# A change to a kernel

A Trainium2 kernel in Tile. Each change is traced through the code before it is run; then its result is given, and at the end why.

## The inputs

From the reference program:

~~~python
kernel_name = 'mk_seq_postln_d1_jaxref_r2_db3043'
_drawn_inputs = setup_inputs
def setup_inputs(seed: int=0):
    np.random.seed(seed)
    _w = jnp.asarray
    def _L0_attn_setup():
        import jax, jax.numpy as jnp
        import numpy as np
        import math
        D_MODEL = 512
        NHEAD = 16
        M = 128
        D_K = D_MODEL // NHEAD
        EPS = 1e-06
        def create_orf(key, d_k, m):
            k1, k2 = jax.random.split(key)
            n_blocks = math.ceil(m / d_k)
            blocks = jax.random.normal(k1, (n_blocks, d_k, d_k), dtype=jnp.float32)
            q, _ = jnp.linalg.qr(blocks)
            scale = jnp.linalg.norm(jax.random.normal(k2, (m, d_k), dtype=jnp.float32), axis=1)
            return scale[:, None] * q.reshape(-1, d_k)[:m]
        def feature_map(x, orf):
            m, d_k = orf.shape
            proj = x @ orf.T / d_k ** 0.25
            norm = jnp.sum(x * x, axis=-1, keepdims=True) / (2.0 * math.sqrt(d_k))
            return (jnp.exp(proj - norm) + EPS) / math.sqrt(m)
        key = jax.random.key(seed)
        ks = jax.random.split(key, 10)
        s = 1.0 / math.sqrt(D_MODEL)
        inp = {'x': jax.random.normal(ks[0], (4, 2048, D_MODEL), dtype=jnp.float32)}
        names = ['q', 'k', 'v', 'o']
        for i, n in enumerate(names):
            inp[f'W{n}'] = jax.random.uniform(ks[1 + 2 * i], (D_MODEL, D_MODEL), dtype=jnp.float32, minval=-s, maxval=s)
            inp[f'b{n}'] = jax.random.uniform(ks[2 + 2 * i], (D_MODEL,), dtype=jnp.float32, minval=-s, maxval=s)
        inp['orf'] = create_orf(ks[9], D_K, M)
        return inp
    _L0_attn_in = _L0_attn_setup()
    def _L0_ffn_setup():
        import jax, jax.numpy as jnp
        import numpy as np
        EPS = 1e-05
        @jax.custom_vjp
        def ste_quantize(w):
            scale = jnp.maximum(jnp.mean(jnp.abs(w)), EPS)
            return jnp.clip(jnp.round(w / scale), -1.0, 1.0)
        def _ste_fwd(w):
            return (ste_quantize(w), None)
        def _ste_bwd(_, g):
            return (g,)
        ste_quantize.defvjp(_ste_fwd, _ste_bwd)
        key = jax.random.key(seed)
        k1, k2 = jax.random.split(key)
        x = jax.random.normal(k1, (8, 4096, 512), dtype=jnp.float32)
        weight = jax.random.normal(k2, (512, 512), dtype=jnp.float32) * 0.02
        return {'x': x, 'weight': weight}
    _L0_ffn_in = _L0_ffn_setup()
    _d = {'L0_attn_x': _L0_attn_in['x'], 'L0_attn_Wq': _L0_attn_in['Wq'], 'L0_attn_bq': _L0_attn_in['bq'], 'L0_attn_Wk': _L0_attn_in['Wk'], 'L0_attn_bk': _L0_attn_in['bk'], 'L0_attn_Wv': _L0_attn_in['Wv'], 'L0_attn_bv': _L0_attn_in['bv'], 'L0_attn_Wo': _L0_attn_in['Wo'], 'L0_attn_bo': _L0_attn_in['bo'], 'L0_attn_orf': _L0_attn_in['orf'], 'L0_ffn_weight': _L0_ffn_in['weight']}
    _x0 = _d['L0_attn_x']
    _d['L0_attn_x'] = jax.random.normal(jax.random.fold_in(jax.random.key(seed), 1), (8, 1024, 512), dtype=_x0.dtype)
    del _x0
    return _d
def setup_inputs(seed=0):
    import zlib
    import numpy as np
    out = dict(_drawn_inputs(seed))
    spreads = {}
    factors = {}
    for name, (base, spread) in spreads.items():
        noise = np.random.default_rng([zlib.crc32(name.encode()), seed]).standard_normal(out[name].shape)
        drawn = base * np.exp(spread * noise) if base else spread * noise
        out[name] = jnp.asarray(drawn.astype(out[name].dtype))
    for name, factor in factors.items():
        out[name] = (out[name] * factor).astype(out[name].dtype)
    return out
~~~

## The kernel

This version passes the check below.

~~~python
import bisect
import math
from contextlib import ExitStack
import concourse.bass as bass
import concourse.tile as tile
from concourse import mybir
from concourse._compat import with_exitstack
from concourse.masks import make_identity
F32 = mybir.dt.float32
F16 = mybir.dt.float16
AF = mybir.ActivationFunctionType
ALU = mybir.AluOpType
AX = mybir.AxisListType
PSUM = bass.MemoryType.PSUM
DRAM = bass.MemoryType.DRAM
P = 128
NB, L, D = 8, 1024, 512
NTOK = NB * L
H, DK, M = 16, 32, 128
TB = 512
NBLK = NTOK // TB
BPB = L // TB
NTT = TB // P
KT = D // P
HPT = P // DK
EPS_F = 1e-6
EPS_LN = 1e-5
EPS_Q = 1e-5
ORF_SCALE = float(DK) ** -0.25
NEG_NORM = -1.0 / (2.0 * math.sqrt(DK))
QK_SCALE = 2.0**8
QK_MAX = 2.0**15
NORM_SCALE = NEG_NORM / QK_SCALE**2
ORF_UP = 2.0**7
NORM_ROW = QK_SCALE * ORF_UP
NORM_LOW = 2.0**10
EXP_SCALE = 1.0 / NORM_ROW
X1_SCALE = 2.0**8
NF = 3 * DK + 2
SPLITTER = 2.0**23 + 1.0
TINY = 1e-30
XBUFS = 8
YBUFS = 5
EBUFS = 10
STAGING = {"k": "rb", "v": "esum", "q": "rb", "o": "xraw"}
class Order:
    def __init__(self):
        self.tensor, self.others = [], []
    def pe(self, place, length, fn, *args):
        step = {"place": place, "length": length, "fn": fn, "args": args, "n": len(self.tensor)}
        self.tensor.append(step)
        return step
    def gen(self, places, length, gen):
        places = list(places)
        for n, place in enumerate(places):
            if n == len(places) - 1:
                step = self.pe(place, length, lambda: [None for _ in gen])
            else:
                self.pe(place, length, lambda: next(gen, None))
        return step
    def at(self, place, fn, *args):
        self.others.append((None, place, len(self.others), fn, args))
    def after(self, step, delay, fn, *args):
        self.others.append((step, delay, len(self.others), fn, args))
    def emit(self):
        steps = sorted(self.tensor, key=lambda s: (s["place"], s["n"]))
        now, places, times = -1e9, [], []
        for s in steps:
            s["start"] = max(now, s["place"])
            s["end"] = now = s["start"] + s["length"]
            places.append(s["place"])
            times.append(s["start"])
        out = [(s["start"], 0, s["n"], s["fn"], s["args"]) for s in steps]
        for step, d, n, fn, args in self.others:
            if step is None:
                k = bisect.bisect_right(places, d) - 1
                time = d if k < 0 else max(d, times[k])
            else:
                time = step["end"] + d
            out.append((time, 1, n, fn, args))
        for _, _, _, fn, args in sorted(out, key=lambda s: s[:3]):
            fn(*args)
@with_exitstack
def tile_postln_layer(
    ctx: ExitStack,
    tc: tile.TileContext,
    x: bass.AP,
    xT: bass.AP,
    wqT: bass.AP,
    wkT: bass.AP,
    wvT: bass.AP,
    woT: bass.AP,
    bqT: bass.AP,
    bkT: bass.AP,
    bv: bass.AP,
    bo: bass.AP,
    orfT3: bass.AP,
    wfT: bass.AP,
    rows: bass.AP,
    pick: bass.AP,
    out: bass.AP,
):
    nc = tc.nc
    const = ctx.enter_context(tc.tile_pool(name="const", bufs=1))
    sb = ctx.enter_context(tc.tile_pool(name="sb", bufs=2))
    dram = ctx.enter_context(tc.tile_pool(name="dram", bufs=16, space=DRAM))
    pj = ctx.enter_context(tc.tile_pool(name="pj", bufs=6, space=PSUM))
    pacc = ctx.enter_context(tc.tile_pool(name="pacc", bufs=1, space=PSUM))
    def ctile(shape, dt, name):
        return const.tile(shape, dt, tag=name, name=name)
    def half(name):
        return sb.tile([P, TB], F32, tag="half", name=name, bufs=11)
    def block(tag, name):
        return sb.tile([P, KT, TB], F32, tag=tag, name=name, bufs=1)
    def small(shape, name, bufs=4):
        return sb.tile(shape, F32, tag="s" + "_".join(str(n) for n in [*shape, bufs]), name=name, bufs=bufs)
    ident = ctile([P, P], F32, "ident")
    make_identity(nc, ident)
    ones = ctile([P, P], F32, "ones")
    nc.gpsimd.memset(ones, 1.0)
    order = Order()
    class Largest:
        def __init__(self, name):
            self.name, self.parts = name, None
        def piece(self, kt, raw):
            if self.parts is None:
                self.parts = small([P, KT], f"amax_{self.name}", 8)
            nc.vector.tensor_reduce(self.parts[:, kt : kt + 1], raw, AX.X, ALU.max, apply_absolute_value=True)
        def whole(self, raw):
            self.parts = small([P, KT], f"amax_{self.name}", 8)
            nc.vector.tensor_reduce(self.parts, raw, AX.X, ALU.max, apply_absolute_value=True)
        def close(self):
            self.col = small([P, 1], f"acol_{self.name}", 24)
            nc.vector.tensor_reduce(self.col, self.parts, AX.X, ALU.max)
        def turn(self):
            ps = pj.tile([P, P], F32, tag="pj", name=f"amt_{self.name}")
            nc.tensor.matmul(ps[0:1, :], self.col, ident, start=True, stop=True)
            self.turned = ps
        def across(self):
            self.row = small([P, 1], f"arow_{self.name}", 24)
            nc.vector.tensor_reduce(self.row[0:1, :], self.turned[0:1, :], AX.X, ALU.max)
        def spread(self):
            self.all = pj.tile([P, 2], F32, tag="pj", name=f"ams_{self.name}")
            nc.tensor.matmul(self.all[:, 0:1], ones[0:1, :], self.row[0:1, :], start=True, stop=True)
        def keep(self, out):
            nc.vector.tensor_scalar_max(out, self.all[:, 0:1], TINY)
        def steps(self, place, gap=3.0):
            step = order.pe(place, 0.15, self.turn)
            order.after(step, 0.2, self.across)
            return order.pe(place + gap, 0.15, self.spread)
    def power_of_two(out, m, name):
        a = small([P, 1], f"pa_{name}", 24)
        nc.vector.tensor_scalar_mul(a, m, SPLITTER)
        b = small([P, 1], f"pb_{name}", 24)
        nc.vector.tensor_sub(b, a, m)
        nc.vector.tensor_sub(out, a, b)
    def scale_pair(up, down, m, name):
        p = small([P, 1], f"pp_{name}", 24)
        power_of_two(p, m, name)
        nc.vector.tensor_scalar_mul(down, p, 2.0**-14)
        nc.vector.reciprocal(up, down)
    xm = ctile([P, NBLK], F32, "xm")
    xup = ctile([P, NBLK], F32, "xup")
    xdown = ctile([P, NBLK], F32, "xdown")
    wm = ctile([P, 4], F32, "wm")
    wup = ctile([P, 4], F32, "wup")
    wdn = ctile([P, 4], F32, "wdn")
    vsum_w = ctile([P, 1], F32, "vsum_w")
    WHICH = {"k": 0, "v": 1, "q": 2, "o": 3}
    weights = {}
    class W:
        def __init__(self, src, which):
            self.src, self.which, self.c = src, which, slice(WHICH[which], WHICH[which] + 1)
            self.largest = Largest(f"w{which}")
        def load(self):
            self.raw = block(STAGING[self.which], f"wraw_{self.which}")
            nc.sync.dma_start(self.raw, self.src.rearrange("(k p) o -> p k o", p=P))
        def measure(self):
            self.largest.whole(self.raw)
            self.largest.close()
        def scale(self):
            c = self.c
            self.largest.keep(wm[:, c])
            scale_pair(wup[:, c], wdn[:, c], wm[:, c], f"w{self.which}")
            if self.which in "kq":
                nc.vector.tensor_scalar_mul(wdn[:, c], wdn[:, c], QK_SCALE)
        def tiles(self):
            self.h = ctile([P, KT, D], F16, f"wh_{self.which}")
            self.l = ctile([P, KT, D], F16, f"wl_{self.which}")
            weights[self.which] = self
        def high(self, kt):
            nc.scalar.activation(self.h[:, kt, :], self.raw[:, kt, :], AF.Copy, scale=wup[:, self.c])
        def low(self, kt):
            c, raw = self.c, self.raw[:, kt, :]
            nc.vector.scalar_tensor_tensor(
                self.l[:, kt, :], raw, wup[:, c], self.h[:, kt, :], op0=ALU.mult, op1=ALU.subtract
            )
        def total(self):
            ps = pj.tile([P, 2], F32, tag="pj", name=f"wtot_{self.which}")
            nc.tensor.matmul(ps[:, 0:1], ones, self.largest.col, start=True, stop=True)
            self.totals = ps
        def keep_total(self):
            nc.vector.tensor_copy(vsum_w, self.totals[:, 0:1])
    class X:
        def __init__(self, t):
            self.t, self.c = t, slice(t, t + 1)
            self.h, self.l = [], []
            self.down, self.bounds = {}, {}
            self.largest = Largest(f"x{t}")
        def load(self):
            t = self.t
            self.raw = block("xraw", f"xraw_{t}")
            nc.sync.dma_start(self.raw, xT.rearrange("(k p) n -> p k n", p=P)[:, :, t * TB : (t + 1) * TB])
        def measure(self):
            self.largest.whole(self.raw)
            self.largest.close()
        def scale(self):
            t, c = self.t, self.c
            self.largest.keep(xm[:, c])
            scale_pair(xup[:, c], xdown[:, c], xm[:, c], f"x{t}")
        def unscale(self, which):
            for w in which:
                d = small([P, 1], f"down_{w}_{self.t}", 24)
                nc.vector.tensor_mul(d, xdown[:, self.c], wdn[:, weights[w].c])
                self.down[w] = d
                if w in "kq":
                    up = small([P, 1], f"up_{w}_{self.t}", 24)
                    nc.vector.reciprocal(up, d)
                    bias = biases[w]
                    top = small([P, KT], f"top_{w}_{self.t}", 12)
                    nc.vector.tensor_scalar_mul(top, bias.top, up)
                    bottom = small([P, KT], f"bottom_{w}_{self.t}", 12)
                    nc.vector.tensor_scalar_mul(bottom, bias.bottom, up)
                    self.bounds[w] = top, bottom
        def high(self, kt):
            t, c = self.t, self.c
            xh = sb.tile([P, TB], F16, tag="xh", name=f"xh_{t}_{kt}", bufs=XBUFS)
            nc.scalar.activation(xh, self.raw[:, kt, :], AF.Copy, scale=xup[:, c])
            self.h.append(xh)
        def low(self, kt):
            t, c = self.t, self.c
            xl = sb.tile([P, TB], F16, tag="xl", name=f"xl_{t}_{kt}", bufs=XBUFS)
            nc.vector.scalar_tensor_tensor(
                xl, self.raw[:, kt, :], xup[:, c], self.h[kt], op0=ALU.mult, op1=ALU.subtract
            )
            self.l.append(xl)
    def project(w, xs, i, name):
        ps = pj.tile([P, TB], F32, tag="pj", name=name)
        c = slice(i * P, (i + 1) * P)
        n = 0
        for a, b in ((w.h, xs.h), (w.l, xs.h), (w.h, xs.l)):
            for kt in range(KT):
                nc.tensor.matmul(ps, a[:, kt, c], b[kt], start=(n == 0), stop=(n == 3 * KT - 1))
                n += 1
            if n < 3 * KT:
                yield
        return ps
    def token_product(ah, al, tt, w, name):
        c = slice(tt * P, (tt + 1) * P)
        ps = pj.tile([P, D], F32, tag="pj", name=name)
        n = 0
        for a, wt in ((ah, w.h), (ah, w.l), (al, w.h)):
            for kt in range(KT):
                nc.tensor.matmul(ps, a[kt][:, c], wt[:, kt, :], start=(n == 0), stop=(n == 3 * KT - 1))
                n += 1
            if n < 3 * KT:
                yield
        return ps
    ws = {which: W(src, which) for which, src in (("k", wkT), ("v", wvT), ("q", wqT), ("o", woT))}
    for w in ws.values():
        w.tiles()
    x0, w0 = X(0), ws["k"]
    w0.raw, x0.raw = block(STAGING["k"], "wraw_k"), block("xraw", "xraw_0")
    for kt in range(KT):
        nc.sync.dma_start(w0.raw[:, kt, :], wkT[kt * P : (kt + 1) * P, :])
        nc.scalar.dma_start(x0.raw[:, kt, :], xT[kt * P : (kt + 1) * P, 0:TB])
        w0.largest.piece(kt, w0.raw[:, kt, :])
        x0.largest.piece(kt, x0.raw[:, kt, :])
    class Bias:
        def __init__(self, src, which):
            self.b = ctile([P, KT], F32, f"b{which}_sb")
            self.top = ctile([P, KT], F32, f"b{which}_top")
            self.bottom = ctile([P, KT], F32, f"b{which}_bottom")
            nc.scalar.dma_start(self.b, src)
        def scale(self):
            nc.vector.tensor_scalar_mul(self.b, self.b, QK_SCALE)
            nc.vector.tensor_scalar(self.top, self.b, -1.0, QK_MAX, op0=ALU.mult, op1=ALU.add)
            nc.vector.tensor_scalar(self.bottom, self.b, -1.0, -QK_MAX, op0=ALU.mult, op1=ALU.add)
    bk = Bias(bkT, "k")
    bq = Bias(bqT, "q")
    biases = {"k": bk, "q": bq}
    bv_sb = ctile([P, D], F32, "bv_sb")
    nc.scalar.dma_start(bv_sb, bv.rearrange("(o d) -> o d", o=1).to_broadcast([P, D]))
    bo_sb = ctile([P, D], F32, "bo_sb")
    nc.scalar.dma_start(bo_sb, bo.rearrange("(o d) -> o d", o=1).to_broadcast([P, D]))
    row_sb = ctile([P, KT + 2], F32, "row_sb")
    nc.scalar.dma_start(row_sb, rows)
    sel = ctile([P, DK], F32, "sel")
    nc.gpsimd.memset(sel, 0.0)
    selv = sel.rearrange("p (a b) -> p a b", b=HPT)
    for j in range(HPT):
        nc.gpsimd.memset(selv[DK * j : DK * (j + 1), :, j], 1.0)
    neg_half = ctile([P, 1], F32, "neg_half")
    nc.gpsimd.memset(neg_half, -0.5)
    of = ctile([NF, M], F16, "of")
    setup = sb.tile([P, KT, M], F32, tag="rest", name="setup", bufs=2)
    o_raw, o_s, o_l, n_row = (setup[:, n, :] for n in range(4))
    feats = slice(0, 3 * DK)
    nc.scalar.dma_start(o_raw[feats], orfT3)
    def features():
        nc.vector.tensor_scalar(o_s[feats], o_raw[feats], ORF_SCALE, ORF_UP, op0=ALU.mult, op1=ALU.mult)
        nc.vector.tensor_copy(of[feats, :], o_s[feats])
        nc.vector.tensor_sub(o_l[feats], o_s[feats], of[feats, :])
        nc.vector.tensor_copy(of[2 * DK : 3 * DK, :], o_l[2 * DK : 3 * DK])
        nc.vector.memset(n_row[3 * DK : NF], NORM_ROW / NORM_LOW)
        nc.vector.memset(n_row[3 * DK : 3 * DK + 1], NORM_ROW)
        nc.vector.tensor_copy(of[3 * DK : NF, :], n_row[3 * DK : NF])
    skv_all = ctile([P, NB, KT], F32, "skv_all")
    sks_all = ctile([P, NB], F32, "sks_all")
    oup = ctile([P, NB], F32, "oup")
    odown = ctile([P, NB], F32, "odown")
    bv_max = ctile([P, 1], F32, "bv_max")
    class Ternary:
        def __init__(self):
            self.w = ctile([P, KT, D], F16, "tern")
            self.scale = ctile([P, 1], F32, "wscale")
            self.down = ctile([P, 1], F32, "wdown")
        def load(self):
            self.raw = block("rb", "wraw_f")
            nc.sync.dma_start(self.raw, wfT.rearrange("(k p) o -> p k o", p=P))
        def sums(self):
            self.sum = sb.tile([P, KT], F32, tag="wsum", name="wsum", bufs=1)
            nc.vector.tensor_reduce(self.sum, self.raw, AX.X, ALU.add, apply_absolute_value=True)
        def total(self):
            self.ps = pj.tile([P, KT], F32, tag="pj", name="tot_ps")
            nc.tensor.matmul(self.ps, ones, self.sum, start=True, stop=True)
        def scales(self):
            tot = sb.tile([P, 1], F32, tag="tot", name="tot", bufs=1)
            nc.vector.tensor_reduce(tot, self.ps, AX.X, ALU.add)
            nc.vector.tensor_scalar(self.scale, tot, 1.0 / (D * D), EPS_Q, op0=ALU.mult, op1=ALU.max)
            nc.vector.tensor_scalar_mul(self.down, self.scale, 1.0 / X1_SCALE)
            self.bounds = sb.tile([P, 2], F32, tag="hs", name="hs", bufs=1)
            nc.vector.tensor_scalar_mul(self.bounds[:, 0:1], self.scale, 0.5)
            nc.vector.tensor_scalar_mul(self.bounds[:, 1:2], self.scale, -0.5)
        def split(self, kt):
            lt = half(f"lt_{kt}")
            raw, hs = self.raw[:, kt, :], self.bounds
            nc.vector.tensor_scalar(lt, raw, hs[:, 1:2], None, op0=ALU.is_lt)
            nc.vector.scalar_tensor_tensor(self.w[:, kt, :], raw, hs[:, 0:1], lt, op0=ALU.is_gt, op1=ALU.subtract)
    tern = Ternary()
    class Stacked:
        def __init__(self, t, which, bias, xs):
            self.t, self.which, self.bias, self.xs = t, which, bias, xs
            self.ps, self.sqs, self.ds, self.st, self.part, self.rest = {}, {}, {}, {}, {}, {}
        def proj(self, i):
            self.ps[i] = yield from project(weights[self.which], self.xs, i, f"{self.which}_ps_{self.t}_{i}")
        def clamp(self, i):
            ps = self.ps[i]
            top, bottom = self.xs.bounds[self.which]
            nc.vector.tensor_scalar(ps, ps, top[:, i : i + 1], bottom[:, i : i + 1], op0=ALU.min, op1=ALU.max)
        def high(self, i):
            tag = f"{self.which}_{self.t}_{i}"
            part = sb.tile([P, 2, TB], F16, tag="part", name=f"part_{tag}", bufs=3)
            sq = sb.tile([P, TB], F32, tag="sq", name=f"sq_{tag}", bufs=4)
            b, down = self.bias.b[:, i : i + 1], self.xs.down[self.which]
            nc.scalar.activation(part[:, 1, :], self.ps[i], AF.Identity, bias=b, scale=down)
            nc.scalar.activation(sq, self.ps[i], AF.Square, bias=b, scale=down)
            self.part[i], self.sqs[i] = part, sq
        def remainder(self, i):
            self.rest[i] = sb.tile([P, TB], F32, tag="rest", name=f"rest_{self.which}_{self.t}_{i}", bufs=2)
            nc.vector.scalar_tensor_tensor(
                self.rest[i],
                self.ps[i],
                self.xs.down[self.which],
                self.part[i][:, 1, :],
                op0=ALU.mult,
                op1=ALU.subtract,
            )
        def low(self, i):
            nc.scalar.activation(
                self.part[i][:, 0, :], self.rest[i], AF.Identity, bias=self.bias.b[:, i : i + 1]
            )
        def spill(self, i, r):
            if i not in self.ds:
                self.ds[i] = dram.tile([2, DK, HPT, TB], F16, tag="ds", name=f"ds_{self.which}_{self.t}_{i}")
            nc.sync.dma_start(self.ds[i][r].rearrange("d j t -> j d t"), self.part[i][:, r, :])
        def project(self, i, places):
            step = gen(places, 0.87, self.proj(i))
            after(step, 0.3, self.clamp, i)
            after(step, 1.2, self.high, i)
            after(step, 3.0, self.remainder, i)
            after(step, 3.0, self.spill, i, 1)
            after(step, 4.2, self.low, i)
            after(step, 5.5, self.spill, i, 0)
        def norm(self):
            self.nps = pj.tile([P, TB], F32, tag="pj", name=f"n_ps_{self.which}_{self.t}")
            for i in range(KT):
                nc.tensor.matmul(self.nps[DK * i : DK * (i + 1), :], sel, self.sqs[i], start=True, stop=True)
        def norm_high(self):
            self.n2 = sb.tile([P, 2, TB], F16, tag="n", name=f"n_{self.which}_{self.t}", bufs=1)
            nc.scalar.mul(self.n2[:, 0, :], self.nps, NORM_SCALE)
        def norm_rest(self):
            self.nr = half(f"nr_{self.which}_{self.t}")
            nc.vector.scalar_tensor_tensor(
                self.nr, self.nps, NORM_SCALE, self.n2[:, 0, :], op0=ALU.mult, op1=ALU.subtract
            )
        def norm_low(self):
            nc.scalar.mul(self.n2[:, 1, :], self.nr, NORM_LOW)
        def norm_store(self):
            self.dn = dram.tile([P, 2, TB], F16, tag="dn", name=f"dn_{self.which}_{self.t}", bufs=3)
            nc.sync.dma_start(self.dn, self.n2)
        def norms(self, place):
            step = pe(place, 0.6, self.norm)
            after(step, 0.3, self.norm_high)
            after(step, 1.8, self.norm_rest)
            after(step, 3.0, self.norm_low)
            after(step, 4.0, self.norm_store)
        def stack(self, i):
            st = sb.tile([P, HPT, TB], F16, tag="st", name=f"st_{self.which}_{self.t}_{i}", bufs=5)
            ds = self.ds[i].rearrange("r d j t -> (r d) j t")
            nc.sync.dma_start(st[0 : 2 * DK], ds)
            nc.sync.dma_start(st[2 * DK : 3 * DK], ds[DK : 2 * DK])
            self.st[i] = st
        def stack_norm(self, i):
            nc.sync.dma_start(
                self.st[i][3 * DK : NF], self.dn[DK * i : DK * i + HPT].rearrange("j r t -> r j t")
            )
    class KBlock(Stacked):
        def __init__(self, t, xs):
            super().__init__(t, "k", bk, xs)
            self.b, self.half = divmod(t, BPB)
            self.vps, self.vs, self.eps, self.es = {}, {}, {}, {}
        def v(self, tt):
            self.vps[tt] = yield from token_product(
                self.xs.h, self.xs.l, tt, weights["v"], f"v_ps_{self.t}_{tt}"
            )
        def v_bias(self, tt):
            self.vs[tt] = half(f"v_{self.t}_{tt}")
            nc.vector.scalar_tensor_tensor(
                self.vs[tt], self.vps[tt], self.xs.down["v"], bv_sb, op0=ALU.mult, op1=ALU.add
            )
        def v_sum(self, tt, sums):
            vs = self.vs
            if self.half == 0 and tt == 0:
                return
            if self.half == 0 and tt == 1:
                sums["v"] = sb.tile([P, D], F32, tag="vsum", name=f"vsum_{self.b}", bufs=1)
                nc.gpsimd.tensor_tensor(sums["v"], vs[0], vs[1], op=ALU.add)
            else:
                nc.gpsimd.tensor_tensor(sums["v"], sums["v"], vs[tt], op=ALU.add)
        def values(self, tt, places, sums):
            step = gen(places, 0.87, self.v(tt))
            after(step, 0.3, self.v_bias, tt)
            after(step, 1.3, self.v_sum, tt, sums)
        def product(self, i, tt):
            c = slice(tt * P, (tt + 1) * P)
            ps = pj.tile([P, HPT, M], F32, tag="pj", name=f"kf_ps_{self.t}_{i}_{tt}")
            for j in range(HPT):
                nc.tensor.matmul(ps[:, j, :], self.st[i][0:NF, j, c], of, start=True, stop=True)
            self.eps[i, tt] = ps
        def exp(self, i, tt):
            e = sb.tile([P, HPT, M], F32, tag="e", name=f"e_{self.t}_{i}_{tt}", bufs=EBUFS)
            nc.scalar.activation(e, self.eps[i, tt], AF.Exp, scale=EXP_SCALE)
            self.es[i, tt] = e
        def e_sum(self, i, tt, sums):
            if self.half == 0 and i == 0 and tt == 1:
                sums["e"] = block("esum", f"esum_{self.b}")
            if self.half == 0 and tt == 0:
                return
            es = sums["e"][:, i, :]
            before = es
            if self.half == 0 and tt == 1:
                before = self.es[i, 0].rearrange("p j m -> p (j m)")
            nc.gpsimd.tensor_tensor(es, before, self.es[i, tt].rearrange("p j m -> p (j m)"), op=ALU.add)
        def feature(self, i, tt, place, sums):
            step = pe(place, 0.23, self.product, i, tt)
            after(step, 0.3, self.exp, i, tt)
            after(step, 1.3, self.e_sum, i, tt, sums)
        def kv(self, i, sums):
            b = self.b
            if self.half == 0 and i == 0:
                sums["kvt"] = pacc.tile([P, D], F32, tag="kvt", name=f"kvt_ps_{b}")
            for tt in range(NTT):
                first = self.half == 0 and tt == 0
                last = self.half == BPB - 1 and tt == NTT - 1
                e = self.es[i, tt]
                for j in range(HPT):
                    nc.tensor.matmul(
                        sums["kvt"][DK * j : DK * (j + 1), i * P : (i + 1) * P],
                        self.vs[tt][:, i * P + DK * j : i * P + DK * (j + 1)],
                        e[:, j, :],
                        start=(first and i == 0),
                        stop=last,
                        skip_group_check=True,
                    )
        def v_total(self, sums):
            self.vs_ps = pj.tile([P, KT, 2], F32, tag="pj", name=f"vs_ps_{self.b}")
            for i in range(KT):
                nc.tensor.matmul(
                    self.vs_ps[:, i, :], sums["v"][:, i * P : (i + 1) * P], ones[:, 0:2], start=True, stop=True
                )
        def close_kv(self, sums):
            b = self.b
            vse = sb.tile([P, KT, 2], F32, tag="vse", name=f"vse_{b}", bufs=1)
            nc.vector.tensor_scalar_mul(vse, self.vs_ps, EPS_F)
            kvt = sb.tile([P, KT, M], F32, tag="t3", name=f"kvt_{b}", bufs=3)
            for i in range(KT):
                nc.vector.tensor_scalar_add(kvt[:, i, :], sums["kvt"][:, i * P : (i + 1) * P], vse[:, i, 0:1])
            self.red = sb.tile([P, KT + 1], F32, tag="red", name=f"red_{b}", bufs=1)
            nc.vector.tensor_reduce(self.red[:, 0:KT], kvt, AX.X, ALU.add)
            nc.vector.tensor_scalar_mul(skv_all[:, b, :], self.red[:, 0:KT], EPS_F)
            self.closed = [kvt]
        def k_total(self, sums):
            self.ks_ps = pj.tile([P, KT, M], F32, tag="pj", name=f"ks_ps_{self.b}")
            for j in range(HPT):
                nc.tensor.matmul(
                    self.ks_ps[DK * j : DK * (j + 1), :, :],
                    ones[:, 0:DK],
                    sums["e"][:, :, j * M : (j + 1) * M],
                    start=True,
                    stop=True,
                )
        def close_sums(self):
            b = self.b
            kst = sb.tile([P, KT, M], F32, tag="t3", name=f"kst_{b}", bufs=3)
            for i in range(KT):
                nc.vector.tensor_scalar(
                    kst[:, i, :], self.ks_ps[:, i, :], L * EPS_F, row_sb[:, i : i + 1], op0=ALU.add, op1=ALU.mult
                )
            red = self.red
            nc.vector.tensor_reduce(red[:, KT : KT + 1], kst, AX.XY, ALU.add)
            nc.vector.tensor_scalar(
                sks_all[:, b : b + 1], red[:, KT : KT + 1], EPS_F, row_sb[:, KT : KT + 1], op0=ALU.mult, op1=ALU.add
            )
            self.closed.append(kst)
        def turn(self, n):
            self.tp = pj.tile([P, KT, P], F32, tag="pj", name=f"kv_tp_{self.b}_{n}")
            for i in range(KT):
                nc.tensor.transpose(self.tp[:, i, :], self.closed[n][:, i, :], ident)
        def keep(self, n):
            if n == 0:
                kvs[self.b] = sb.tile([P, 2, D], F32, tag="kv", name=f"kv_{self.b}", bufs=1)
            nc.vector.tensor_copy(kvs[self.b][:, n, :], self.tp.rearrange("p i d -> p (i d)"))
        def out_scale(self):
            b = self.b
            c = slice(b, b + 1)
            m = small([P, 1], f"vm_{b}", 24)
            nc.vector.tensor_max(m, xm[:, self.t - 1 : self.t], xm[:, self.t : self.t + 1])
            m2 = small([P, 1], f"vm2_{b}", 24)
            nc.vector.tensor_scalar(m2, m, vsum_w, float(KT), op0=ALU.mult, op1=ALU.mult)
            m3 = small([P, 1], f"vm3_{b}", 24)
            nc.vector.tensor_add(m3, m2, bv_max)
            scale_pair(oup[:, c], odown[:, c], m3, f"o{b}")
            nc.vector.tensor_mul(odown[:, c], odown[:, c], wdn[:, weights["o"].c])
        def close(self, places, sums):
            after(pe(places[0], 0.4, self.v_total, sums), 0.3, self.close_kv, sums)
            after(pe(places[1], 0.7, self.k_total, sums), 0.3, self.close_sums)
            after(pe(places[2], 0.45, self.turn, 0), 0.3, self.keep, 0)
            after(pe(places[2] + 1.5, 0.45, self.turn, 1), 0.3, self.keep, 1)
            at(places[2] + 3.0, self.out_scale)
    kvs = {}
    class QBlock(Stacked):
        def __init__(self, t, xs):
            super().__init__(t, "q", bq, xs)
            self.b = t // BPB
            self.qps, self.qf, self.nums, self.num, self.y = {}, {}, {}, {}, {}
            self.ohs, self.ols, self.x1t = {}, {}, {}
            self.ops, self.tps, self.x1h, self.rs, self.mv, self.ve = {}, {}, {}, {}, {}, {}
        def product(self, n):
            i, j = divmod(n, HPT)
            self.qps[n] = pj.tile([P, TB], F32, tag="pj", name=f"qf_ps_{self.t}_{n}")
            nc.tensor.matmul(self.qps[n], of, self.st[i][0:NF, j, :], start=True, stop=True)
        def exp(self, n):
            e = sb.tile([P, TB], F32, tag="e", name=f"qf_{self.t}_{n}", bufs=EBUFS)
            nc.scalar.activation(e, self.qps[n], AF.Exp, scale=EXP_SCALE)
            self.qf[divmod(n, HPT)] = e
        def feature(self, n, place):
            after(pe(place, 0.23, self.product, n), 0.3, self.exp, n)
        def products(self, i):
            kvl = kvs[self.b]
            if i == 0:
                self.den = pacc.tile([P, TB], F32, tag="acc", name=f"den_{self.t}")
            ps = pj.tile([P, TB], F32, tag="pj", name=f"num_ps_{self.t}_{i}")
            for n, (to, first, last) in enumerate(((ps, True, True), (self.den, i == 0, i == KT - 1))):
                for j in range(HPT):
                    nc.tensor.matmul(
                        to[DK * j : DK * (j + 1), :],
                        kvl[:, n, i * P + DK * j : i * P + DK * (j + 1)],
                        self.qf[i, j],
                        start=first,
                        stop=last,
                        skip_group_check=True,
                    )
            self.nums[i] = ps
        def numerator(self, i):
            self.num[i] = half(f"num_{self.t}_{i}")
            nc.scalar.activation(self.num[i], self.nums[i], AF.Identity, bias=skv_all[:, self.b, i : i + 1])
        def denominator(self):
            t, b = self.t, self.b
            rd = sb.tile([P, TB], F32, tag="t3", name=f"rd_{t}", bufs=3)
            nc.scalar.activation(rd, self.den, AF.Identity, bias=sks_all[:, b : b + 1])
            self.rd = rd
        def denominator_store(self):
            self.dd = dram.tile([H, TB], F32, tag="dd", name=f"dd_{self.t}", bufs=2)
            for j in range(HPT):
                nc.sync.dma_start(self.dd[KT * j : KT * (j + 1)], self.rd[DK * j : DK * j + KT, :])
        def recip_load(self):
            n = H * TB // P
            self.r0 = sb.tile([P, n], F32, tag="r0", name=f"r0_{self.t}", bufs=2)
            nc.sync.dma_start(self.r0, self.dd.rearrange("h (c n) -> (h c) n", n=n))
        def recip(self):
            nc.vector.reciprocal(self.r0, self.r0)
            nc.vector.tensor_scalar_mul(self.r0, self.r0, oup[:, self.b : self.b + 1])
        def recip_store(self):
            n = H * TB // P
            self.dr = dram.tile([H, TB], F32, tag="dr", name=f"dr_{self.t}", bufs=2)
            nc.sync.dma_start(self.dr.rearrange("h (c n) -> (h c) n", n=n), self.r0)
        def recip_spread(self):
            self.rb = block("rb", f"rb_{self.t}")
            for j in range(HPT):
                nc.sync.dma_start(
                    self.rb[DK * j : DK * (j + 1)].rearrange("p i t -> p (i t)"),
                    self.dr[KT * j : KT * (j + 1)].rearrange("(o i) t -> o (i t)", o=1).to_broadcast([DK, KT * TB]),
                )
        def attend(self, i, place):
            step = pe(place, 1.9, self.products, i)
            after(step, 0.3, self.numerator, i)
            if i == KT - 1:
                after(step, 0.9, self.denominator)
                after(step, 2.0, self.denominator_store)
                for n, fn in enumerate((self.recip_load, self.recip, self.recip_store, self.recip_spread)):
                    after(step, (5.5, 8.5, 10.0, 12.5)[n], fn)
        def quotient(self, i):
            nc.vector.tensor_mul(self.num[i], self.num[i], self.rb[:, i, :])
        def out_high(self, i):
            self.ohs[i] = sb.tile([P, TB], F16, tag="oh", name=f"oh_{self.t}_{i}", bufs=4)
            nc.scalar.copy(self.ohs[i], self.num[i])
        def out_low(self, i):
            self.ols[i] = sb.tile([P, TB], F16, tag="ol", name=f"ol_{self.t}_{i}", bufs=4)
            nc.vector.tensor_tensor(self.ols[i], self.num[i], self.ohs[i], op=ALU.subtract)
        def divide(self, i, place):
            at(place, self.quotient, i)
            at(place + 0.9, self.out_high, i)
            at(place + 2.4, self.out_low, i)
        def moments(self, tt, name):
            st = sb.tile([P, 6], F32, tag="bst", name=f"st_{name}", bufs=4)
            nc.vector.bn_stats(st, self.y[tt])
            mv = sb.tile([P, 2], F32, tag="mv", name=f"mv_{name}", bufs=8)
            nc.vector.bn_aggr(mv, st)
            ve = sb.tile([P, 1], F32, tag="ve", name=f"ve_{name}", bufs=8)
            nc.vector.tensor_scalar_add(ve, mv[:, 1:2], EPS_LN)
            self.mv[name], self.ve[name] = mv, ve
        def power(self, name):
            self.rs[name] = sb.tile([P, 1], F32, tag="rs", name=f"rs_{name}", bufs=8)
            nc.gpsimd.tensor_tensor(self.rs[name], self.ve[name], neg_half, op=ALU.pow)
        def shift(self, name):
            self.ve[name] = sb.tile([P, 1], F32, tag="mr", name=f"mr_{name}", bufs=8)
            nc.vector.scalar_tensor_tensor(
                self.ve[name], self.mv[name][:, 0:1], -1.0, self.rs[name], op0=ALU.mult, op1=ALU.mult
            )
        def apply(self, tt, name):
            y = self.y[tt]
            nc.scalar.activation(y, y, AF.Identity, bias=self.ve[name], scale=self.rs[name])
        def layernorm(self, step, tt, name):
            after(step, 1.1, self.moments, tt, name)
            after(step, 2.5, self.power, name)
            after(step, 3.7, self.shift, name)
            after(step, 4.2, self.apply, tt, name)
        def residual(self, tt):
            t = self.t
            r0 = t * TB + tt * P
            if t >= NBLK - 2:
                if tt == 0:
                    self.y4 = block(("xraw", "esum")[t % 2], f"y_{t}")
                self.y[tt] = self.y4[:, tt, :]
            else:
                self.y[tt] = sb.tile([P, D], F32, tag="y", name=f"y_{t}_{tt}", bufs=YBUFS)
            nc.sync.dma_start(self.y[tt], x[r0 : r0 + P, :])
        def residual_bias(self, tt):
            y = self.y[tt]
            nc.gpsimd.tensor_tensor(y, y, bo_sb, op=ALU.add)
        def attn(self, tt):
            self.ops[tt] = yield from token_product(
                self.ohs, self.ols, tt, weights["o"], f"o_ps_{self.t}_{tt}"
            )
        def attn_add(self, tt):
            y = self.y[tt]
            nc.vector.scalar_tensor_tensor(
                y, self.ops[tt], odown[:, self.b : self.b + 1], y, op0=ALU.mult, op1=ALU.add
            )
        def output(self, tt, places):
            step = gen(places, 0.87, self.attn(tt))
            after(step, 0.3, self.attn_add, tt)
            self.layernorm(step, tt, f"a_{self.t}_{tt}")
        def turn(self, tt):
            self.tps[tt] = pj.tile([P, KT, P], F32, tag="pj", name=f"x1_tp_{self.t}_{tt}")
            for kt in range(KT):
                nc.tensor.transpose(self.tps[tt][:, kt, :], self.y[tt][:, kt * P : (kt + 1) * P], ident)
        def x1_high(self, tt):
            self.x1h[tt] = sb.tile([P, KT, P], F16, tag="x1h", name=f"x1h_{self.t}_{tt}", bufs=4)
            nc.scalar.mul(self.x1h[tt], self.tps[tt], X1_SCALE)
        def x1_low(self, tt):
            xl = sb.tile([P, KT, P], F16, tag="x1l", name=f"x1l_{self.t}_{tt}", bufs=4)
            nc.vector.scalar_tensor_tensor(
                xl, self.tps[tt], X1_SCALE, self.x1h[tt], op0=ALU.mult, op1=ALU.subtract
            )
            self.x1t[tt] = self.x1h[tt], xl
        def turned(self, tt, place):
            step = pe(place, 0.45, self.turn, tt)
            after(step, 0.3, self.x1_high, tt)
            after(step, 1.7, self.x1_low, tt)
        def ffn(self, tt):
            ps = pj.tile([P, D], F32, tag="pj", name=f"f_ps_{self.t}_{tt}")
            n = 0
            for a in self.x1t[tt]:
                for kt in range(KT):
                    nc.tensor.matmul(ps, a[:, kt, :], tern.w[:, kt, :], start=(n == 0), stop=(n == 2 * KT - 1))
                    n += 1
                if n < 2 * KT:
                    yield
            self.ops[tt] = ps
        def ffn_add(self, tt):
            y = self.y[tt]
            nc.vector.scalar_tensor_tensor(y, self.ops[tt], tern.down, y, op0=ALU.mult, op1=ALU.add)
        def store(self, tt):
            r0 = self.t * TB + tt * P
            nc.sync.dma_start(out[r0 : r0 + P, :], self.y[tt])
        def last(self, tt, places):
            step = gen(places, 0.87, self.ffn(tt))
            after(step, 0.3, self.ffn_add, tt)
            self.layernorm(step, tt, f"f_{self.t}_{tt}")
            after(step, 5.3, self.store, tt)
    at, gen, pe, after = order.at, order.gen, order.pe, order.after
    U = 74.0
    blocks = [(KBlock(t, xs), QBlock(t, xs)) for t, xs in ((t, x0 if t == 0 else X(t)) for t in range(NBLK))]
    sums = [{} for _ in range(NB)]
    at(-16.0, w0.largest.close)
    at(-16.0, x0.largest.close)
    w0.largest.steps(-15.0, 1.5)
    x0.largest.steps(-14.9, 1.5)
    at(-13.0, w0.scale)
    at(-12.5, x0.scale)
    for kt in range(KT):
        at(-10.0 + 2.0 * kt, w0.high, kt)
        at(-9.9 + 2.0 * kt, x0.high, kt)
        at(-9.0 + 2.0 * kt, w0.low, kt)
        at(-8.9 + 2.0 * kt, x0.low, kt)
    at(-2.0, bk.scale)
    at(-1.0, x0.unscale, "k")
    at(12.0, bq.scale)
    at(18.0, features)
    at(50.0, lambda: nc.vector.tensor_reduce(bv_max, bv_sb, AX.X, ALU.max, apply_absolute_value=True))
    for n, which in enumerate("vqo"):
        w, a = ws[which], (1.0, 13.0, 23.0)[n]
        at(a - 11.0, w.load)
        at(a, w.measure)
        step = w.largest.steps(a + 3.0, 2.0)
        after(step, 0.2, w.scale)
        if which != "o":
            after(step, 0.5, x0.unscale, which)
        if which == "v":
            after(pe(a + 7.0, 0.1, w.total), 0.3, w.keep_total)
        for kt in range(KT):
            after(step, 1.0 + 1.6 * kt, w.high, kt)
            after(step, 1.8 + 1.6 * kt, w.low, kt)
    at(52.0, tern.load)
    at(66.0, tern.sums)
    after(pe(69.0, 0.1, tern.total), 0.3, tern.scales)
    for kt in range(KT):
        at(71.0 + kt, tern.split, kt)
    for t in range(NBLK):
        k, q = blocks[t]
        a = U * t
        s = sums[k.b]
        early = t < 2
        if t > 0:
            xs = k.xs
            p = a - 46.0 if t > 1 else a - 20.0
            at(a - 72.0 if t > 1 else a - 36.0, xs.load)
            at(p, xs.measure)
            step = xs.largest.steps(p + 4.0)
            after(step, 0.2, xs.scale)
            after(step, 0.4, xs.unscale, "kvq")
            for kt in range(KT):
                gap = 2.5 if t > 1 else 1.6
                at(p + 9.0 + gap * kt, xs.high, kt)
                at(p + 9.0 + gap * kt + (3.0 if t > 1 else 1.2), xs.low, kt)
        k0, v0, q0 = (0.0, 14.5, 29.0) if t == 0 else (0.0, 28.5, 41.5)
        ks, vs, qs = (3.0, 3.0, 4.0) if t == 0 else (3.6, 3.2, 4.6)
        for i in range(KT):
            k.project(i, [a + k0 + ks * i + 1.2 * n for n in range(3)])
            k.values(i, [a + v0 + vs * i + 1.0 * n for n in range(3)], s)
            q.project(i, [a + q0 + qs * i + 1.3 * n for n in range(3)])
            f, fs = (34.0, 1.6) if early else (31.0, 1.9)
            at(a + f - 9.5 + 4 * fs * i, k.stack, i)
            at(a + f - 6.5 + 4 * fs * i, k.stack_norm, i)
            for tt in range(NTT):
                k.feature(i, tt, a + f + fs * (4 * i + tt), s)
            pe(a + (44.0, 51.0, 57.5, 64.5)[i], 1.0, k.kv, i, s)
        k.norms(a + k0 + 18.5)
        q.norms(a + U + 1.5)
        if k.half == BPB - 1:
            k.close([a + 75.0, a + 79.0, a + 85.5], s)
        c, w, lead = a + 2 * U + 8.5, 2.2, 11.0
        if t >= NBLK - 2:
            c, w, lead = NBLK * U + (12.0, 27.0)[t % 2], 0.9, 7.0
        for i in range(KT):
            at(c + 4 * w * i - lead, q.stack, i)
            at(c + 4 * w * i - lead + 0.1, q.stack_norm, i)
            q.attend(i, c + w * (4 * i + 3) + (2.3 if w > 1.0 else 1.6))
        for n in range(KT * HPT):
            q.feature(n, c + w * n)
        u = a + 3 * U
        y, r, m, d, f = u - 13.6, u + 9.0, u + 2.0, u + 16.0, u + 45.0
        ys, rs, ms, fs = 4.6, 1.5, 2.2, 5.0
        if t >= NBLK - 3:
            n = t - NBLK + 3
            u = NBLK * U
            d = u + (0.0, 55.0, 67.5)[n]
            y = u + (-13.6, 0.0, 20.0)[n]
            r = (-1.0 if n == 0 else -12.0) + d
            m = d - (8.0, 6.5, 6.5)[n]
            f = u + (42.0, 77.5, 88.0)[n]
            ys, rs, ms, fs = (4.6 if n == 0 else 0.5), (4.2 if n == 0 else 1.5), 1.4, 2.0
        for i in range(KT):
            q.divide(i, m + ms * i)
        for tt in range(NTT):
            at(y + ys * tt, q.residual, tt)
            at(r + rs * tt, q.residual_bias, tt)
            q.output(tt, [d + 3.2 * tt + n for n in range(3)])
            q.turned(tt, d + 3.2 * tt + 11.0)
            q.last(tt, [f + fs * tt + n for n in range(2)])
    engines = mybir.EngineType
    with tc.manual_schedule(engines={engines.PE, engines.Pool, engines.SP, engines.DVE, engines.Activation}):
        order.emit()
_INS = ["x", "xT", "wqT", "wkT", "wvT", "woT", "bqT", "bkT", "bv", "bo", "orfT3", "wfT", "rows", "pick"]
_OUT = ((NTOK, D), "float32")
def _layout(inputs):
    import numpy as _np
    def c(a):
        return _np.ascontiguousarray(a)
    a = {k: _np.asarray(v) for k, v in inputs.items()}
    g = _np.arange(P) % DK
    used = (g < 2 * KT)[:, None] & (g[:, None] % KT == _np.arange(KT))
    rows = _np.zeros((P, KT + 2), _np.float32)
    rows[:, :KT][used] = 1.0
    rows[g >= 2 * KT, KT] = 1.0
    rows[(g >= KT) & (g < 2 * KT), KT + 1] = -1.0
    same = _np.arange(P)[:, None] // DK == _np.arange(P) // DK
    pick = _np.zeros((P, KT, P), _np.float32)
    pick[used[:, :, None] & same[:, None, :]] = 1.0
    x = c(a["L0_attn_x"]).reshape(NTOK, D)
    return {
        "x": x,
        "xT": c(x.T),
        "wqT": c(a["L0_attn_Wq"].T),
        "wkT": c(a["L0_attn_Wk"].T),
        "wvT": c(a["L0_attn_Wv"].T),
        "woT": c(a["L0_attn_Wo"].T),
        "bqT": c(a["L0_attn_bq"].reshape(KT, P).T),
        "bkT": c(a["L0_attn_bk"].reshape(KT, P).T),
        "bv": c(a["L0_attn_bv"]),
        "bo": c(a["L0_attn_bo"]),
        "orfT3": c(_np.concatenate([a["L0_attn_orf"].T] * 3, axis=0)),
        "wfT": c(a["L0_ffn_weight"].T),
        "rows": rows,
        "pick": pick,
    }
def kernel(**inputs):
    import numpy as _np
    import concourse.bacc as _bacc
    import concourse.tile as _tile
    from concourse import mybir as _mybir
    from concourse.bass_utils import run_bass_kernel_spmd as _run
    laid = _layout(inputs)
    nc = _bacc.Bacc("TRN2", target_bir_lowering=False, num_devices=1)
    arrays, args = {}, []
    for name in _INS:
        a = laid[name]
        arrays[f"in_{name}_dram"] = a
        args.append(
            nc.dram_tensor(f"in_{name}_dram", a.shape, _mybir.dt.from_np(a.dtype), kind="ExternalInput").ap()
        )
    shape, dtype = _OUT
    args.append(nc.dram_tensor("out_0_dram", shape, _mybir.dt.from_np(_np.dtype(dtype)), kind="ExternalOutput").ap())
    with _tile.TileContext(nc, schedule_with_timeline_sim=True) as tc:
        tile_postln_layer(tc, *args)
    r = _run(nc, [arrays], core_ids=[0])
    return r.results[0]["out_0_dram"].reshape(NB, L, D)
~~~

## The check

Each version is built for the chip and then run in the instruction-level simulator with its race detector on. The run must end, and the outputs must be finite and agree with the reference within bounds. A version can fail by a data race, a semaphore race, a deadlock, NaN or inf, wrong values, a read of memory that it has not written, or a refusal by the build. The simulator fills memory that was never written with NaN and refuses most reads of bytes that still belong to an earlier tile. Tile gives a tile its slot at its first write; tiles of one tag take their slots in the order in which the code first writes them, while other ready work may be reordered; a deadlock over slots is found when the kernel is built.

## Change 1, to the kernel above

~~~diff
--- before.py
+++ after.py
@@ -633,10 +633,12 @@
         def quotient(self, i):
             nc.vector.tensor_mul(self.num[i], self.num[i], self.rb[:, i, :])
         def out_high(self, i):
-            self.ohs[i] = sb.tile([P, TB], F16, tag="oh", name=f"oh_{self.t}_{i}", bufs=4)
+            tag, bufs = ("xh", XBUFS) if self.t == NBLK - 1 else ("oh", 4)
+            self.ohs[i] = sb.tile([P, TB], F16, tag=tag, name=f"oh_{self.t}_{i}", bufs=bufs)
             nc.scalar.copy(self.ohs[i], self.num[i])
         def out_low(self, i):
-            self.ols[i] = sb.tile([P, TB], F16, tag="ol", name=f"ol_{self.t}_{i}", bufs=4)
+            tag, bufs = ("xl", XBUFS) if self.t == NBLK - 1 else ("ol", 4)
+            self.ols[i] = sb.tile([P, TB], F16, tag=tag, name=f"ol_{self.t}_{i}", bufs=bufs)
             nc.vector.tensor_tensor(self.ols[i], self.num[i], self.ohs[i], op=ALU.subtract)
         def divide(self, i, place):
             at(place, self.quotient, i)
@@ -816,12 +818,12 @@
         if t >= NBLK - 3:
             n = t - NBLK + 3
             u = NBLK * U
-            d = u + (0.0, 55.0, 67.5)[n]
+            d = u + (0.0, 57.5, 69.5)[n]
             y = u + (-13.6, 0.0, 20.0)[n]
             r = (-1.0 if n == 0 else -12.0) + d
-            m = d - (8.0, 6.5, 6.5)[n]
-            f = u + (42.0, 77.5, 88.0)[n]
-            ys, rs, ms, fs = (4.6 if n == 0 else 0.5), (4.2 if n == 0 else 1.5), 1.4, 2.0
+            m = d - (14.0, 8.5, 8.5)[n]
+            f = u + (42.0, 79.0, 89.0)[n]
+            ys, rs, ms, fs = (4.6 if n == 0 else 0.5), (4.2 if n == 0 else 1.5), (2.2 if n == 0 else 1.6), 2.0
         for i in range(KT):
             q.divide(i, m + ms * i)
         for tt in range(NTT):
~~~

### Trace

1. The diff, hunk by hunk.
 - `out_high`: for block 15, tag `oh` (4 slots) becomes `xh` (8 slots).
 - `out_low`: for block 15, tag `ol` (4) becomes `xl` (8).
 - `d`: block 14 goes from 1184+55.0 to 1184+57.5 and block 15 from +67.5 to +69.5. This moves output matmuls, transposes and layernorms, which use `pj`, `x1h`, `x1l` and the statistics tags.
 - `m`: block 13 goes from d-8 to d-14; blocks 14 and 15 go to d-8.5.
 - `f`: 77.5 becomes 79.0 and 88.0 becomes 89.0.
 - `ms`: 1.4 becomes 2.2 for block 13 and 1.6 for the others. `r` follows `d`.

2. Tags. The new tiles are `[P, TB]` F16, exactly the shape and dtype of `xh_{t}_{kt}` and `xl_{t}_{kt}`, with the same `XBUFS`, so there is no growth. X tiles fill 64 requests per tag, and the last eight belong to blocks 14 and 15. Their last readers are block 15's `q.project`, placed up to 1110+41.5+13.8+2.6 = 1167.9. `oh_15` is first written near 1245.9. The releasing matmuls are all emitted earlier, so this closes. Engines are also unchanged: ScalarE writes SBUF F16 and VectorE writes SBUF F16.

3. Does block 13's earlier quotient still come after `self.rb = block("rb", ...)`? Block 13 has a=962 and c=1118.5. The last attend is placed at 1118.5+33+2.3 = 1153.8. `recip_spread` follows its end by 12.5, hence 1168.2 plus the PE lag. The quotient is placed at 1184-14 = 1170. The nominal margin is only 1.8, so the lag must be computed.

4. PE simulation relative to 1110. Steps in the window are block 15's k, v and q projections, its k `norm` (18.5), its features and `kv`, block 14's q `norm` (1.5), block 13's q features and attends (17.4, 26.2, 35.0, 43.8, each 1.9), block 12's output (16 + 3.2tt + n), its transposes (27 + 3.2tt), and its FFN (45, 46, 50, 51, ...).
 - The attend at 17.4 ends at 20.0 and the output step at 18 ends at 20.87. The attend at 26.2 ends at 30.38.
 - With values from 28.5 and k features from 31, the attend at 35.0 starts at 41.17 and ends at 43.07.
 - The remaining values, features and first q projections push the attend at 43.8 to start at 51.22 and end at 53.12.
 Thus `recip_spread` is emitted at 65.62, later than the quotient's nominal 60. On the nominal number alone, `self.rb` would be missing.

5. Step 4 left out how `at` is resolved: `time = d if k < 0 else max(d, times[k])`, with k the last PE step whose place is at most d. Continuing:
 - `kv` at 44 ends 54.12; FFN at 46 ends 56.96; q projection at 48.7 ends 60.03.
 - `kv` at 51 ends 63.87; q projection at 53.3 ends 65.84; FFN at 56 ends 68.91.
 - `kv` at 57.5 ends 70.78; q projection at 57.9 ends 71.88; the feature at 59.5 starts at 71.88; FFN at 60 starts at 72.11.
 The quotient at place 60 therefore gets time 71.88 or 72.11, after 65.62. Any carried lag moves both. The `AttributeError` suspicion closes with a margin of about 6.

6. Block 13's other order. Quotients are placed at 60, 62.2, 64.4 and 66.6; `out_high` is 0.9 later and `out_low` 2.4 later, the last at 69.0. Output starts at place 74. A PE step with a later place starts strictly after `times[k]`, so all four `ohs` and `ols` exist. `oh_12` readers end near 32.6, so four `oh` slots are free. `rb_12` was read near place 2, before `rb_13` is requested.

7. Block 14. Its last attend is placed at 1196+13.5+1.6 = 1211.1, giving the spread at 1225.5 plus lag. The quotient moves later, 1232.5 to 1233, while PE before it is unchanged, so order is kept. Its last quotient is at 1237.8. `rb_15` in the single `rb` slot is emitted no earlier than 1226.1+1.9+12.5 = 1240.5. The last earlier PE work, block 13's FFN, keeps pace with the same lag, so rb_14's reads precede it. Last `out_low` is at 1240.2, before 1241.5.

8. Block 15. First quotient stays at 1253.5-8.5 = 1245; the last `out_high` is 1250.7 and `out_low` 1252.2, before 1253.5. Residual biases run 1241.5 to 1246, before the first `attn_add`. For block 14 they start at 1229.5, after its residual load at 1184.

9. Is every transpose after `apply`, and every FFN after `x1_low`? PE relative to 1200:
 - Output 14 ends at 44.37, 47.57, 50.77 and 54.29; its turns start at 52.97, 56.90, 59.96 and 63.02. Applies fall at 48.57, 51.77, 54.97 and 58.49, all earlier.
 - Output 15 ends at 56.90, 59.96, 63.02 and 69.14; applies at 61.10, 64.16, 67.22 and 73.34. Its turns start at 66.95, 70.88, 73.94 and 76.13, all later.
 - Block 14's last `x1_low` is 63.47+1.7 = 65.17; its FFN 3 starts at 72.20.
 - Block 15's `x1_low` times are 69.10, 73.03, 76.09 and 78.28; its FFNs start at 74.39, 76.58, 78.32 and 80.06. The smallest gap is 1.8, so no missing `self.x1t[tt]`.

10. Slots in the tail. `x1h15_0` is written near 67.70, after FFN 14_0 ends at 66.08; `x1h15_1` near 71.63, after FFN 14_1 ends at 70.01; `x1h15_2` near 74.69, after the third ends near 72.2. In `pj`, at most two or three accumulations are open together against six slots, so likely no PE wait depends on later PE work. The accumulation starts and stops are untouched, and two live `pj` tiles never share a bank. The Trainium skill's PSUM page makes a bank the collision unit, per quadrant, and no bank assignment within a tile changes.

11. `half` tiles: `num_13` is released sooner than before. `num_14` and `num_15` are eight of eleven, after `vs_15` was last read by `kv` at place 1174.5. `y_14` and `y_15` keep their loads at 1184 and 1204. Statistics tags hold 4 or 8 slots for chains lasting about 3 units. No cycle appears.

12. Weighing. The riskiest access is block 13's quotient reading `self.rb`; `max(d, times[k])` puts it near 72 against 65.6. Next is block 15's last FFN, with about 1.8 in hand. Values are arithmetically unchanged. The forecast is that the version passes.

Verdict before the run: it passes the check (chance of passing: 88 in 100).

### Result

The version passed the check. It also gave the right result on a Trainium2 chip.

## Why change 1 passed

A near version deadlocked:

~~~text
DeadlockException: Deadlock detected!
Tile ol_15_0_15359 (needed by I-15360, InstTensorTensor from kernel.py::640) is waiting for a slot of tag 'ol' of pool 'sb' (bufs=4); all of that tag's slots are held by ol_14_0_15271, ol_14_1_15288, ol_14_2_15301, ol_14_3_15309.
If the tiles on a line above must be live at the same time, raise bufs= for their tag or give some of them another tag.
  line 886, in kernel: with _tile.TileContext(nc, schedule_with_timeline_sim=True) as tc:
~~~

From that version to this one:

~~~diff
--- before.py
+++ after.py
@@ -634,8 +634,10 @@
             nc.vector.tensor_mul(self.num[i], self.num[i], self.rb[:, i, :])
         def out_high(self, i):
-            self.ohs[i] = sb.tile([P, TB], F16, tag="oh", name=f"oh_{self.t}_{i}", bufs=4)
+            tag, bufs = ("xh", XBUFS) if self.t == NBLK - 1 else ("oh", 4)
+            self.ohs[i] = sb.tile([P, TB], F16, tag=tag, name=f"oh_{self.t}_{i}", bufs=bufs)
             nc.scalar.copy(self.ohs[i], self.num[i])
         def out_low(self, i):
-            self.ols[i] = sb.tile([P, TB], F16, tag="ol", name=f"ol_{self.t}_{i}", bufs=4)
+            tag, bufs = ("xl", XBUFS) if self.t == NBLK - 1 else ("ol", 4)
+            self.ols[i] = sb.tile([P, TB], F16, tag=tag, name=f"ol_{self.t}_{i}", bufs=bufs)
             nc.vector.tensor_tensor(self.ols[i], self.num[i], self.ohs[i], op=ALU.subtract)
         def divide(self, i, place):
~~~

The place most easily broken is the four slots of tag `ol` at the handover from block 14 to block 15. With the new times, `ol_15_0` is emitted on VectorE at 1245+2.4 = 1247.4. The last reader of the `ol_14` tiles is block 14's fourth `attn` step, placed at 1241.5+9.6+2 = 1253.1. TensorE issues block 14's first `turn`, placed at 1252.5, before it. That `turn` needs `apply`, which needs `shift` at 1244.37+3.7 = 1248.07, behind `ol_15_0` on VectorE. In the near version this closes a cycle: `ol_15_0` waits for that read, the read stands behind `turn`, and `turn` waits for `shift`. The message names the waiting tile and its four holders; the path through `turn` and `shift` is likely, read from the code.

`tag, bufs = ("xl", XBUFS) if self.t == NBLK - 1 else ("ol", 4)` removes the first edge. Block 15 takes `xl` slots whose last readers are placed by 1167.9. In the starting kernel `shift` came at 1241.87+3.7 = 1245.57, ahead of 1247.4, so four slots sufficed.

The deciding rule comes from the code and message: a slot wait at a first write holds everything later in that engine's fixed order.

The trace in hindsight. The forecast was right. Step 2 decided it for the new tags: the last readers of the X tiles in `xh` and `xl` are placed by 1167.9, long before block 15 asks. The trace never asked why block 15 could not stay on `oh` and `ol`, so the cycle through `turn` and `shift` went unseen, and step 12 ranks the `self.rb` order as riskiest instead. That order was a sound doubt, and the recount gives 65.62 for the spread against about 72 for the quotient. Step 10's sentence that no PE wait depends on later PE work was asserted from a slot count rather than traced through the VectorE order; the result settles it for this version.

To carry over. When places move in a hand-ordered schedule, check for each tag that the last read of the old tiles does not stand, on its engine, behind work that needs an instruction queued after the new tile's first write.
